# A change to a kernel

A Trainium2 kernel in Tile. Each change is traced through the code before it is run; then its result is given, and at the end why.

## The inputs

From the reference program:

~~~python
kernel_name = 'mk_gnn_preln_d2_gnn_r8_11e7a7'
~~~

The reference program's inputs, by name, type and shape:

~~~text
x: float32 [6250, 128]
src: int32 [200000]
dst: int32 [200000]
edge_attr_4: float32 [200000, 4]
edge_attr_8: float32 [200000, 8]
L0_gnn_W1: float32 [128, 64]
L0_gnn_al1: float32 [4, 16]
L0_gnn_ar1: float32 [4, 16]
L0_gnn_b1: float32 [64]
L0_gnn_W2: float32 [64, 128]
L0_gnn_al2: float32 [1, 128]
L0_gnn_ar2: float32 [1, 128]
L0_gnn_b2: float32 [128]
L1_gnn_W_lin0_feat: float32 [32, 32]
L1_gnn_W_lin1_feat: float32 [32, 32]
L1_gnn_W_lin0_self: float32 [32, 32]
L1_gnn_W_lin1_self: float32 [32, 32]
L1_gnn_W_mlp1: float32 [8, 64]
L1_gnn_W_mlp2: float32 [64, 64]
L1_gnn_W_tp: float32 [4, 64, 32]
L1_gnn_Wf0: float32 [64, 32]
L1_gnn_Wf1: float32 [64, 32]
~~~

## The kernel

This version passes the check below. Parts that the changes do not touch are left out, as marked.

~~~python
import math
from collections import deque
from contextlib import ExitStack
import concourse.bass as bass
import concourse.tile as tile
from concourse import mybir
from concourse.bass import ds
from concourse.masks import make_identity
from concourse._compat import with_exitstack
F32 = mybir.dt.float32
BF16 = mybir.dt.bfloat16
F32R = mybir.dt.float32r
I32 = mybir.dt.int32
I16 = mybir.dt.int16
AF = mybir.ActivationFunctionType
OP = mybir.AluOpType
AX = mybir.AxisListType
SP = mybir.EngineType.SP
PSUM = bass.MemoryType.PSUM
DRAM = bass.MemoryType.DRAM
P = 128
SB = 8
GROUPS = ((0, 8), (8, 8), (16, 8), (24, 8), (32, 2))
K = 34
CAP = P * K
W = 2
WCAP = 128
WSEG = 160
# ... lines 29 to 37 stand in the diff
STEEP = 2.0 ** 60
SPREAD = 60.0
SLOPE = 0.2
EPS = 1e-5
# ... lines 42 to 48 stand in the diff
    NB = -(-N // P)
    FULL = N // P
    REST = N - FULL * P
    HD = W1.shape[1]
    H1, DH = al1.shape
    HID, MUL = Wtp.shape[1], Wtp.shape[2]
    NRAD = attr8.shape[1]
    NCHUNK = E // (GP * GK)
    assert NCHUNK * GP * GK == E and E >= CAP and E % (GP * SEG) == 0
    assert D == P and D == 4 * MUL and 2 * HID == P
    ROWT = E // GP
    NPR = SB // 2
    WB = P // W
    NSW = NB * WB
    NC = -(-NSW // P)
    NKEY = NB * W
    NQ = 4
# ... lines 66 to 72 stand in the diff
    const = ctx.enter_context(tc.tile_pool(name="const", bufs=1))
    dram = ctx.enter_context(tc.tile_pool(name="dram", bufs=1, space=DRAM))
    work = ctx.enter_context(tc.tile_pool(name="work", bufs=2))
    ps_acc = ctx.enter_context(tc.tile_pool(name="ps_acc", bufs=1, space=PSUM))
    ps_one = ExitStack()
# ... lines 78 to 83 stand in the diff
        return ps_sm.tile([P, 512], F32, tag="small", name="small")
    def quad():
        return small().rearrange("p (j c) -> p j c", j=4)
    def bank():
        return ps_bank.tile([P, 512], F32, tag="small" if ps_bank is ps_sm else "bank", name="bank")
    def whole():
        return ps_acc.tile([P, 512], F32, tag="acc", name="whole")
    ident = const.tile([P, P], F32, name="ident")
    make_identity(nc, ident)
    slot = slot_s = const.tile([P, P], F32, name="slot")
    nc.gpsimd.iota(slot, pattern=[[1, P]], base=0, channel_multiplier=0,
                   allow_small_or_imprecise_dtypes=True)
    starts = const.tile([P, NB + 1], F32, name="starts")
    nc.gpsimd.iota(starts, pattern=[[P, NB + 1]], base=0, channel_multiplier=0,
                   allow_small_or_imprecise_dtypes=True)
    own = const.tile([P, 1], F32, name="own")
    nc.gpsimd.iota(own, pattern=[[0, 1]], base=0, channel_multiplier=1,
                   allow_small_or_imprecise_dtypes=True)
    own_start = const.tile([P, 1], F32, name="own_start")
    nc.gpsimd.iota(own_start, pattern=[[0, 1]], base=0, channel_multiplier=P,
                   allow_small_or_imprecise_dtypes=True)
    own_w = const.tile([P, NC], F32, name="own_w")
    nc.gpsimd.iota(own_w, pattern=[[W * P, NC]], base=0, channel_multiplier=W,
                   allow_small_or_imprecise_dtypes=True)
    ones = const.tile([P, 1], F32, name="ones")
    nc.vector.memset(ones, 1.0)
    eps = const.tile([P, 1], F32, name="eps")
    nc.vector.memset(eps, EPS)
    def load_x():
        nc.vector.memset(xt[:, FULL, :], 0.0)
        for b in range(0, FULL, 8):
            n = min(8, FULL - b)
            (nc.scalar, nc.sync)[b // 8 % 2].dma_start(
                xt[:, b:b + n, :], x[b * P:(b + n) * P, :].rearrange("(b p) f -> p b f", p=P))
        nc.scalar.dma_start(xt[:REST, FULL, :], x[FULL * P:, :])
    mid = ctx.enter_context(tc.tile_pool(name="mid", bufs=1))
# ... lines 120 to 227 stand in the diff
            skip_runtime_bounds_check_because="first is clamped to this range where it is computed")
    srcw = pool.tile([P, NB, K], I32, name="srcw")
    dstw = pool.tile([P, NB, K], F32, name="dstw")
    raw_dst = {}
    def load_window(b):
        r = window_start(b)
        nc.sync.dma_start(srcw[:, b, :], src[ds(r, CAP)].rearrange("(p k) -> p k", p=P))
        raw_dst[b] = work.tile([P, K], I32, name="dsti", bufs=AHEAD)
        nc.sync.dma_start(raw_dst[b], dst[ds(r, CAP)].rearrange("(p k) -> p k", p=P))
    def shift_window(b):
# ... lines 238 to 245 stand in the diff
            for j in range(n):
                norm_stats(mv[:, j, :], b0 + j)
        sd = pool.tile([P, n], F32, name=f"sd{n}")
        nc.scalar.activation(sd, mv[:, :, 1], AF.Sqrt, bias=eps)
        scale = pool.tile([P, n], F32, name=f"scale{n}")
        nc.vector.reciprocal(scale, sd)
        bias = pool.tile([P, n], F32, name=f"bias{n}")
        nc.vector.scalar_tensor_tensor(bias, mv[:, :, 0], -1.0, scale, op0=OP.mult, op1=OP.mult)
        return scale, bias
    def transposed(srcs, rows, evict):
        ps = bank().rearrange("p (j c) -> p j c", j=4)
        for j, s in enumerate(srcs):
            nc.tensor.transpose(ps[:rows, j, :], s, ident)
        t = work.tile([P, 4, P], F32, name="transp")
        evict(t[:rows, :len(srcs), :], ps[:rows, :len(srcs), :])
        return t
    def gather(G, table, idx, n):
        for c in range(n):
            nc.gpsimd.indirect_dma_start(
                out=G[:, c, :], out_offset=None, in_=table,
                in_offset=bass.IndirectOffsetOnAxis(ap=idx[:, c:c + 1], axis=0))
# ... lines 267 to 311 left out
        pt = quad()
# ... lines 313 to 347 left out
        si = work.tile([P, GK], I32, name="si")
        di = work.tile([P, GK], I32, name="dgi")
# ... lines 350 to 362 left out
        ps = small()
# ... lines 364 to 370 left out
        nc.vector.tensor_scalar(wide, wide, SPREAD, None, op0=OP.is_gt)
# ... lines 372 to 376 left out
    def once_more(pool, gath, table, R, er, H, again, some, each, then):
# ... lines 378 to 380 left out
        base = pool.tile([P, 1], F32, name="base")
# ... lines 382 to 388 left out
        with tc.If(flag_of(some[0:1, 0:1]) > 0):
            with tc.For_i(0, NB, 1) as b:
                with tc.If(flag_of(again[0:1, ds(b, 1)]) > 0):
# ... lines 392 to 401 left out
                    with tc.For_i(0, NCHUNK, 1) as i:
                        si, di = load_chunk(i)
# ... lines 404 to 418 left out
    def shares(fin, g, acc, n, H):
# ... lines 420 to 423 left out
        nc.vector.tensor_tensor(g.rearrange("p n (h d) -> p n h d", h=H),
                                acc[:, :, :HD].rearrange("p n (h d) -> p n h d", h=H),
                                inv[:, :n, :, None].to_broadcast([P, n, H, d]), op=OP.mult)
    def rows_of(table, b0, n):
        return table[b0 * P:(b0 + n) * P, :].rearrange("(b p) f -> p b f", p=P)
    ext1 = const.tile([D, HD + 2 * H1], F32, name="ext1")
    w1t = transposed([w1_sb], HD, nc.vector.tensor_copy)
    ps = small()
# ... lines 432 to 445 stand in the diff
    table2 = dram.tile([NB * P, R2], F32, name="table2")
    table3 = dram.tile([NB * P, D], F32, name="table3")
    xtd = dram.tile([NB * P, D], F32, name="xtd")
    counts = [dram.tile([NQ, P, NB * QN], BF16, name=f"counts{b}") for b in range(NB)]
    rhs2d = dram.tile([P, NB, 2, C2], BF16, name="rhs2d")
    er2 = mid.tile([P, NB, 1], F32, name="er2")
# ... lines 452 to 454 left out
    slot_k = pool.tile([P, P, 2], BF16, name="slot_k")
    nc.gpsimd.iota(slot_k, pattern=[[1, P], [0, 2]], base=0, channel_multiplier=0,
                   allow_small_or_imprecise_dtypes=True)
    slot_b = pool.tile([P, P], BF16, name="slot_b")
    nc.gpsimd.iota(slot_b, pattern=[[1, P]], base=0, channel_multiplier=0,
                   allow_small_or_imprecise_dtypes=True)
# ... lines 461 to 526 stand in the diff
    ps_dn = ps_one.enter_context(tc.tile_pool(name="ps_dn", bufs=1, space=PSUM))
    slots = ps_one.enter_context(tc.tile_pool(name="ps_slots", bufs=1, space=PSUM)).tile([P, 512], F32, name="slots")
    nc.vector.tensor_copy(slots[:, :P], slot_k.rearrange("p k j -> p (k j)").bitcast(F32))
    nc.vector.tensor_copy(slots[:, P:P + P // 2], slot_b.bitcast(F32))
    slot_k = slots[:, :P].bitcast(BF16).rearrange("p (k j) -> p k j", j=2)
    slot = slots[:, P:P + P // 2].bitcast(BF16)
    b1_sb = const.tile([P, HD], F32, name="b1_sb")
# ... lines 534 to 564 stand in the diff
    HW = 4 * C1 + 1
    rhs1 = [dram.tile([P, NB, HW], BF16, name=f"rhs1{q}") for q in range(H1 // 2)]
    deg1 = pool.tile([P, DENSE1], F32, name="deg1")
    def fill_rhs1(b0, n):
        t = dn.tile([P, HS, R1], F32, tag="some", name="t1c", bufs=1)
        nc.sync.dma_start(t[:, :n], rows_of(table1, b0, n))
        for q in range(H1 // 2):
            x = dn.tile([P, HS, 2, 2, DH + 1], F32, name="x1", bufs=1)
            for j in range(2):
                for h in range(2):
                    g = 2 * q + h
                    xh = x[:, :n, h, j if h == 0 else 1 - j]
                    ex = t[:, :n, HD + (1 + j) * H1 + g:HD + (1 + j) * H1 + g + 1]
                    nc.vector.tensor_tensor(xh[..., :DH], t[:, :n, g * DH:(g + 1) * DH], ex.to_broadcast([P, n, DH]),
                                            op=OP.mult)
                    nc.vector.tensor_copy(xh[..., DH:], ex)
            r = dn.tile([P, HS, HW], BF16, name="rc")
            nc.vector.memset(r[:, :, 2 * C1:2 * C1 + 1], 1.0)
            for h in range(2):
                rh = r[:, :n, h * (2 * C1 + 1):h * (2 * C1 + 1) + 2 * C1].rearrange("p b (f s) -> p b f s", s=3)
                xh = x[:, :n, h].rearrange("p b j d -> p b (j d)")
                nc.scalar.copy(rh[..., 0], xh)
                nc.vector.tensor_tensor(xh, xh, rh[..., 0], op=OP.subtract)
                nc.scalar.copy(rh[..., 1], xh)
# ... lines 589 to 612 stand in the diff
        fetched[c] = run
# ... lines 614 to 620 stand in the diff
        nc.vector.tensor_scalar(key, di, own_w[:, c:c + 1], None, op0=OP.subtract)
        nc.vector.scalar_tensor_tensor(far, key, -1.0, key, op0=OP.add, op1=OP.mult)
        nc.vector.scalar_tensor_tensor(key, hi, float(W), key, op0=OP.mult, op1=OP.add)
        nc.vector.scalar_tensor_tensor(key, far, 1e4, key, op0=OP.mult, op1=OP.add)
        nc.vector.tensor_scalar(hi, si, P - 1, None, op0=OP.bitwise_and)
        lo = far
        nc.vector.tensor_copy(lo, hi)
        m = min(P, NSW - c * P)
        ps = quad()
        for j, v in enumerate((lo, key)):
            nc.tensor.transpose(ps[:, j, :m], v[:m, :], ident[:m, :m])
        t = cut.tile([P, 2, P], BF16, name="turned", bufs=2)
        nc.scalar.copy(t[:, :, :m], ps[:, :2, :m])
        return t
    gath = one.enter_context(tc.tile_pool(name="gath", bufs=6))
    build = one.enter_context(tc.tile_pool(name="build", bufs=2))
    written = set()
    def count(b, quarter):
# ... lines 639 to 642 left out
        for j, (o, m) in enumerate(((lo, P), (ky, NKEY))):
            shape = [P, WQ // 2, m, 2]
# ... lines 645 to 672 left out
        ps = small()
        for j in range(n):
            nc.tensor.matmul(ps[:, 2 * j:2 * j + 2], gt[:HD, j, :], ext2, start=True, stop=True)
        ps = ps[:, :2 * n].rearrange("p (b j) -> p b j", j=2)
        bs = ds(b0, n)
# ... lines 678 to 684 left out
        el = fin.tile([P, 4, 1], F32, name="elc")
# ... lines 686 to 703 left out
        ps = small()
# ... lines 705 to 713 left out
    def dense1():
# ... lines 715 to 726 left out
        for b0, q in passes:
# ... lines 728 to 744 left out
                    up = pool.tile([P, LONG], BF16, tag="row", name="up1", bufs=3)[:, :HS * 4 * P].rearrange(
                        "p (h a) -> p h a", h=HS)
# ... lines 747 to 765 left out
            def end(b0=b0, q=q, sums=sums, total=total):
# ... lines 767 to 772 left out
                for k in range(4):
# ... lines 774 to 777 left out
                    for h in range(2):
                        c = h * (C1 + 1)
                        nc.vector.tensor_reduce(s2[:, k, h], turned[:, 0, c:c + C1].rearrange("p (f s) -> p f s", s=3),
                                                axis=AX.X, op=OP.add)
                    nc.vector.tensor_reduce(v[:, k].rearrange("p h j d -> p h (j d)"),
                                            turned[:, 1:3, :2 * C1].rearrange("p h (f s) -> p h f s", s=3),
                                            axis=AX.X, op=OP.add)
                    if q == 0:
                        nc.vector.tensor_copy(deg1[:, b0 - NG + k:b0 - NG + k + 1], turned[:, 0, C1:C1 + 1])
                for h in range(2):
# ... lines 788 to 790 left out
                    for j in range(2):
                        nc.vector.tensor_tensor(vh[j], vh[j],
                                                pq[:, b0:b0 + 4, j * H1 + g:j * H1 + g + 1].to_broadcast([P, 4, DH + 1]),
                                                op=OP.mult)
                    nc.vector.tensor_add(total[:, :, g * DH:(g + 1) * DH], vh[0][..., :DH], vh[1][..., :DH])
                    nc.vector.tensor_add(total[:, :, HD + g:HD + g + 1], vh[0][..., DH:], vh[1][..., DH:])
                if q == H1 // 2 - 1:
                    finish1(b0, 4, total)
            yield [end]
    split = NG // (P // WB) * (P // WB)
    order = [*range(split, NB), *range(split)]
# ... lines 802 to 808 stand in the diff
    late, kept1 = deque(), {}
    def step(new):
        while late:
            late.popleft()()
        late.extend(new)
    def counting(cb, quarter):
        c = chunks.index(cb * WB // P) + 1
        if quarter == 0 and c < NC and chunks[c] not in tables:
            tables[chunks[c]] = cut_windows(chunks[c])
# ... lines 818 to 820 left out
    def attending(b, s, n, oht):
# ... lines 822 to 827 left out
        def end():
            if b % 4 == 0:
                kept1["sums"] = fin.tile([P, 4, HD + H1], F32, name="sums1", bufs=2)
            acc, sums = kept1["acc"], kept1["sums"]
            nc.scalar.copy(sums[:, b % 4, :], acc[:, :HD + H1])
            nc.vector.tensor_add(sums[:, b % 4, :], sums[:, b % 4, :], acc[:, HD + H1:])
            if b % 4 == 3 or b == NG - 1:
                finish1(b // 4 * 4, b % 4 + 1, sums[:, :b % 4 + 1, :])
        scatter = attend(G, dstw[:, b, s:s + n], n, oht[:, s:s + n, :], pq3[:, b].rearrange("p j s -> p (j s)"), H1,
                         acc_of, s == 0, s + n == K)
# ... lines 838 to 851 stand in the diff
            shift_window(b + AHEAD - 1)
        oht = node_hot(low)
        for q, (s, n) in enumerate(GROUPS):
# ... lines 855 to 874 stand in the diff
                if more:
                    step(next(behind, []))
                    more -= 1
                if todo and len(todo) >= more // 2:
                    step(counting(*todo.popleft()))
# ... lines 880 to 882 left out
    for b in range(NG + AHEAD - 1, NB):
# ... lines 884 to 896 left out
    xt = ctx.enter_context(tc.tile_pool(name="xt", bufs=1)).tile([P, NB, D], F32, name="xt")
    tiles = ctx.enter_context(tc.tile_pool(name="tiles", bufs=1))
# ... lines 899 to 905 left out
        raw = dstc.bitcast(I32)
# ... lines 907 to 922 left out
        ps = small()
# ... lines 924 to 938 left out
    with tc.tile_pool(name="att2", bufs=1) as pool, tc.tile_pool(name="dense", bufs=2) as dense, \
# ... lines 940 to 989 left out
        for b0 in range(0, NB, 2):
# ... lines 991 to 1029 left out
            for k in range(n):
                b = b0 + k
                nc.vector.tensor_reduce(parts[:, k], acc[:, k, :, :3 * R2].rearrange("p j (s f) -> p j f s", s=3),
                                        axis=AX.X, op=OP.add)
# ... lines 1034 to 1044 left out
        def all2():
            load_inputs()
            for b0 in range(0, NB, 4):
                deque(finish2(b0, min(4, NB - b0)), 0)
        def keep2(b, tot):
            nc.vector.tensor_copy(acc2[:, ds(b, 1), :], tot)
        once_more(pool, dense, table2, R2, er2, 1, again, some, keep2, all2)
    cw = ctx.enter_context(tc.tile_pool(name="cw", bufs=2))
    ps_two.close()
    ps_big = ctx.enter_context(tc.tile_pool(name="ps_big3", bufs=2, space=PSUM))
    ps_kept = ctx.enter_context(tc.tile_pool(name="ps_kept", bufs=1, space=PSUM))
# ... lines 1056 to 1062 stand in the diff
    nc.scalar.activation(wo_sb[:, :, MUL:].rearrange("p h (u i) -> p h i u", i=3),
                         wf_sb[:, :, MUL:].rearrange("p h (i u) -> p h i u", i=3), AF.Copy, scale=sin)
    def hidden(n, a8t):
        npr = min(n, NPR)
        rows = NRAD if n <= NPR else 2 * NRAD
        x = a8t[:rows]
        for j, (w, size) in enumerate(((wm1_sb[:rows], NRAD), (wm2_sb, HID))):
            ph = ps_kept.tile([P, 4 * P], F32, tag="layer", name="layer")[:, :npr * P]
            keep(nc.tensor.matmul(ph, w, x[:, :npr * P], start=True, stop=True))
# ... lines 1072 to 1076 left out
    def weigh(n, hid, pw):
        for j in range(min(n, NPR)):
            for c in range(j, n, NPR):
                half = slice(c // NPR * HID, (c // NPR + 1) * HID)
# ... lines 1081 to 1098 left out
        w1 = cw.tile([P, SB, MUL], F32, name="w1", bufs=1)
# ... lines 1100 to 1135 left out
        ps = yield
# ... lines 1137 to 1141 left out
        ps = yield
# ... lines 1143 to 1149 left out
    with tc.tile_pool(name="conv", bufs=1) as pool, tc.tile_pool(name="gath3", bufs=6) as gath:
# ... lines 1151 to 1154 left out
        def close(c):
            a = cw.tile([P, 2, 2 * D], F32, name="acc3")
            keep(nc.scalar.copy(a.rearrange("p s f -> p (s f)"), state["acc"]))
            state["sums"] = [a[:, j] for j in range(2)]
            xb = cw.tile([P, D], F32, name="xb")
            nc.sync.dma_start(xb, xtd[ds(first_node(c), P), :])
            ending = finish3(state["sums"], xb, out[ds(first_node(c), P), :])
            next(ending)
            todo.extend([ending, ending])
# ... lines 1164 to 1212 left out
        for _ in range(3):
            next(second, None)
        oh = hots(0)
        rows = fetch(0)
# ... lines 1217 to 1245 left out
        base = pool.tile([P, 1], F32, name="base")
# ... lines 1247 to 1286 left out
_NAMES = ['x', 'src', 'dst', 'edge_attr_4', 'edge_attr_8',
# ... lines 1288 to 1290 left out
def kernel(**inputs):
# ... lines 1292 to 1295 left out
    arrays, args = {}, []
    for name in _NAMES:
        a = np.ascontiguousarray(inputs[name])
        arrays[f"in_{name}"] = a
        args.append(nc.dram_tensor(f"in_{name}", a.shape, mybir.dt.from_np(a.dtype), kind="ExternalInput").ap())
    src, dst, attr4, attr8 = [np.asarray(arrays[f"in_{name}"]) for name in _NAMES[1:5]]
    shape = tuple(np.asarray(inputs['x']).shape)
    e = src.shape[0]
    n_tiles = -(-e // P)
    def in_tiles(a, fill):
        a = np.concatenate([a, np.full((n_tiles * P - e,) + a.shape[1:], fill, a.dtype)])
# ... lines 1307 to 1315 stand in the diff
        gnn_kernel(tc, *args)
    r = run_bass_kernel_spmd(nc, [arrays], core_ids=[0])
    return r.results[0]["out_x"]
~~~

## The check

Each version is built for the chip and then run in the instruction-level simulator with its race detector on. The run must end, and the outputs must be finite and agree with the reference within bounds. A version can fail by a data race, a semaphore race, a deadlock, NaN or inf, wrong values, a read of memory that it has not written, or a refusal by the build. The simulator fills memory that was never written with NaN and refuses most reads of bytes that still belong to an earlier tile. Tile gives a tile its slot at its first write; tiles of one tag take their slots in the order in which the code first writes them, while other ready work may be reordered; a deadlock over slots is found when the kernel is built.

## Change 1, to the kernel above

~~~diff
--- before.py
+++ after.py
@@ -29,9 +29,8 @@
 WSTEP = 16
 HS = 7
 CT, LT = 24, 40
-LAG = 3
 AHEAD = 4
-DENSE1, LAG_D = 16, 7
+DENSE1, LAG_D, AFTER, AFTER_D = 16, 4, 3, 20
 GP, GK, GSB = 125, 16, 4
 SEG = 40
 FAR = 1.0e30
@@ -42,7 +41,8 @@
 @with_exitstack
 def gnn_kernel(ctx: ExitStack, tc: tile.TileContext, x, src, dst, attr4, attr8,
                W1, al1, ar1, b1, W2, al2, ar2, b2,
-               Wl0, Wl1, Ws0, Ws1, Wm1, Wm2, Wtp, Wf0, Wf1, src_t, dst_t, attr4_t, attr8_t, out):
+               Wl0, Wl1, Ws0, Ws1, Wm1, Wm2, Wtp, Wf0, Wf1, src_t, dst_t, attr4_t, attr8_t, runs,
+               a1_w, a2_w, lin_w, wm1_w, wm2_w, wtp_w, wf_w, out):
     nc = tc.nc
     N, D = x.shape
     E = src.shape[0]
@@ -66,7 +66,8 @@
     QN = P // NQ
     WQ, WBANK = WB // NQ, 4
     assert W == 2 and WCAP == P and WQ % WBANK == 0 and WBANK * NKEY <= 512
-    NROW = (E - WCAP) // WSTEP + 1
+    NROW = runs.shape[0]
+    assert NROW == (E - WCAP) // WSTEP + 1
     NT = src_t.shape[1]
     NCH = -(-NT // CT)
     assert NB % HS == 0 and ROWT % WSEG == 0 and REST and HD == P // 2 and (E - WCAP) % WSTEP == 0
@@ -78,6 +79,7 @@
     ps_sm = ps_one.enter_context(tc.tile_pool(name="ps_sm", bufs=2, space=PSUM))
     ps_pre = ExitStack()
     ps_bank = ps_pre.enter_context(tc.tile_pool(name="ps_bank", bufs=2, space=PSUM))
+    keep = tc.keep_in_program_order
     def big():
         return ps_big.tile([P, 8, P], F32, tag="big", name="big")
     def small():
@@ -120,108 +122,124 @@
     gen = ctx.enter_context(tc.tile_pool(name="gen", bufs=1))
     one = ExitStack()
     pool = one.enter_context(tc.tile_pool(name="att1", bufs=1))
-    fin = one.enter_context(tc.tile_pool(name="fin1", bufs=1))
-    aw = one.enter_context(tc.tile_pool(name="aw", bufs=2))
     seek = ExitStack()
     pre = seek.enter_context(tc.tile_pool(name="pre1", bufs=1))
     xt = pre.tile([P, NB, D], F32, name="xt0")
-    df = seek.enter_context(tc.tile_pool(name="df", bufs=1)).tile([GP, ROWT + 1], F32, name="df")
-    listed = ExitStack()
-    find = listed.enter_context(tc.tile_pool(name="find", bufs=1))
-    both = []
-    for name, v in (("di", dst), ("si", src)):
-        t = find.tile([GP, ROWT + WCAP], I32, name=name)
-        nc.vector.memset(t[:, ROWT:], NB * P)
-        rows = v.rearrange("(p t) -> p t", p=GP)
-        nc.sync.dma_start(t[:, :ROWT], rows)
-        nc.sync.dma_start(t[:GP - 1, ROWT:], rows[1:, :WCAP])
-        both.insert(0, t)
+    find = seek.enter_context(tc.tile_pool(name="find", bufs=1))
+    di = find.tile([GP, ROWT + 1], I32, name="di")
+    nc.vector.memset(di[:, ROWT:], NB * P)
+    rows = dst.rearrange("(p t) -> p t", p=GP)
+    nc.sync.dma_start(di[:, :ROWT], rows)
+    nc.sync.dma_start(di[:GP - 1, ROWT:], rows[1:, :1])
+    def load_weights(*pairs):
+        tiles = []
+        for name, w in pairs:
+            tiles.append(const.tile(list(w.shape), F32, name=name))
+            nc.sync.dma_start(tiles[-1], w)
+        return tiles
     w1_sb = const.tile([D, HD], F32, name="w1_sb")
     nc.scalar.dma_start(w1_sb, W1)
+    a1_sb = const.tile([HD, 2 * H1], F32, name="a1_sb")
+    nc.scalar.dma_start(a1_sb, a1_w)
     load_x()
-    w2_sb = const.tile([HD, D], F32, name="w2_sb")
-    nc.scalar.dma_start(w2_sb, W2)
-    a1_sb = const.tile([HD, 2 * H1], F32, name="a1_sb")
-    nc.vector.memset(a1_sb, 0.0)
-    for j, a in ((0, al1), (1, ar1)):
-        for h in range(H1):
-            nc.scalar.dma_start(a1_sb[h * DH:(h + 1) * DH, j * H1 + h:j * H1 + h + 1],
-                                a[h:h + 1, :].rearrange("o d -> d o"))
-    a2_sb = const.tile([D, 2], F32, name="a2_sb")
-    for j, a in ((0, al2), (1, ar2)):
-        nc.scalar.dma_start(a2_sb[:, j:j + 1], a.rearrange("o d -> d o"))
     first_i = const.tile([1, NB], I32, name="first_i")
     over = const.tile([1, NB], F32, name="over")
     falls_at_all = const.tile([1, NB], F32, name="falls_at_all")
     n_edges = const.tile([1, NB], F32, name="n_edges")
     wfirst = const.tile([P, NC], I32, name="wfirst")
-    runs = dram.tile([NROW, 2, WCAP], I16, name="runs")
-    di = both[1]
-    nc.vector.tensor_copy(df, di[:, :ROWT + 1])
-    falls = find.tile([GP, ROWT], F32, tag="row", name="falls")
-    nc.vector.tensor_tensor(falls, df[:, :ROWT], df[:, 1:], op=OP.is_gt)
-    fall = find.tile([GP, 1], F32, name="fall")
-    nc.vector.tensor_reduce(fall, falls, axis=AX.X, op=OP.max)
+    wstarts = find.tile([GP, NC * P], I16, name="wstarts")
+    nc.gpsimd.iota(wstarts, pattern=[[W, NC * P]], base=0, channel_multiplier=0,
+                   allow_small_or_imprecise_dtypes=True)
+    ones_b = find.tile([GP, 1], BF16, name="ones_b")
+    nc.vector.memset(ones_b, 1.0)
+    df = find.tile([GP, ROWT + 1], F32, name="df")
+    dlow = dram.tile([E], BF16, name="dlow")
+    wseg = pool.tile([P, NC], F32, name="wseg")
+    wseg_i = pool.tile([P, NC], I32, name="wseg_i")
+    NSEG = ROWT // WSEG
+    ps_seek = ps_pre.enter_context(tc.tile_pool(name="ps_seek", bufs=1, space=PSUM))
+    pcount = ps_seek.tile([P, 512], F32, name="pcount")
+    def segments(i0, i1):
+        for i in range(i0, i1):
+            below = find.tile([GP, NC * P], BF16, name="belowc", bufs=2)
+            keep(nc.vector.tensor_scalar(below, wstarts, df[:, i * WSEG:i * WSEG + 1], None, op0=OP.is_gt))
+            for c in range(NC):
+                keep(nc.tensor.matmul(pcount[:, c:c + 1], below[:, c * P:(c + 1) * P], ones_b, start=i + c == 0,
+                                      stop=i == NSEG - 1 and c == NC - 1))
+    def window_segments():
+        keep(nc.vector.tensor_scalar(wseg, pcount[:, :NC], -1.0, 0.0, op0=OP.add, op1=OP.max))
+        keep(nc.vector.tensor_copy(wseg_i, wseg))
+    NQS = NC // 5
+    assert NC % NQS == 0
+    wparts = {}
+    wfound = pool.tile([P, NC], F32, name="wfound")
+    def fetch_parts(q):
+        part = find.tile([P, NQS, WSEG], I32, name="wpart_i", bufs=2)
+        for j in range(NQS):
+            nc.gpsimd.indirect_dma_start(
+                out=part[:, j, :], out_offset=None, in_=dst.rearrange("(s t) -> s t", t=WSEG),
+                in_offset=bass.IndirectOffsetOnAxis(ap=wseg_i[:, q * NQS + j:q * NQS + j + 1], axis=0))
+        wparts[q] = part
+    def count_parts(q):
+        less = find.tile([P, NQS, WSEG], F32, name="wpart")
+        cs = slice(q * NQS, (q + 1) * NQS)
+        keep(nc.vector.tensor_tensor(less, wparts.pop(q), own_w[:, cs, None].to_broadcast([P, NQS, WSEG]), op=OP.is_lt))
+        keep(nc.vector.tensor_reduce(wfound[:, cs], less, axis=AX.X, op=OP.add))
+    def window_rows():
+        keep(nc.vector.scalar_tensor_tensor(wfound, wseg, float(WSEG), wfound, op0=OP.mult, op1=OP.add))
+        keep(nc.vector.tensor_scalar(wfound, wfound, float(E - WCAP), None, op0=OP.min))
+        keep(nc.vector.tensor_copy(wfirst, wfound))
+        keep(nc.vector.tensor_scalar(wfirst, wfirst, WSTEP.bit_length() - 1, None, op0=OP.logical_shift_right))
     NS = ROWT // SEG
-    below = find.tile([GP, NB + 1, NS], F32, name="below")
-    nc.vector.tensor_tensor(below, df[:, 0:ROWT:SEG][:, None, :].to_broadcast([GP, NB + 1, NS]),
-                            starts[:GP, :, None].to_broadcast([GP, NB + 1, NS]), op=OP.is_lt)
     nbelow = find.tile([GP, NB + 1], F32, name="nbelow")
-    nc.vector.tensor_reduce(nbelow, below, axis=AX.X, op=OP.add)
-    ps = small()
-    nc.tensor.matmul(ps[:NB + 1, 0:1], nbelow, ones[:GP], start=True, stop=True)
-    nc.tensor.matmul(ps[:NB + 1, 1:2], fall.to_broadcast([GP, NB + 1]), ones[:GP], start=True, stop=True)
     seg = find.tile([NB + 1, 1], F32, name="seg")
-    nc.vector.tensor_scalar(seg, ps[:NB + 1, 0:1], -1.0, 0.0, op0=OP.add, op1=OP.max)
-    seg_i = find.tile([NB + 1, 1], I32, name="seg_i")
-    nc.vector.tensor_copy(seg_i, seg)
+    found = find.tile([NB + 1, 2], F32, name="found")
     part_i = find.tile([NB + 1, SEG], I32, name="part_i")
-    nc.gpsimd.indirect_dma_start(
-        out=part_i, out_offset=None, in_=dst.rearrange("(s t) -> s t", t=SEG),
-        in_offset=bass.IndirectOffsetOnAxis(ap=seg_i[:, 0:1], axis=0))
-    part = find.tile([NB + 1, SEG], F32, name="part")
-    nc.vector.tensor_copy(part, part_i)
-    nc.vector.tensor_scalar(part, part, own_start[:NB + 1], None, op0=OP.is_lt)
-    found = find.tile([NB + 1, 2], F32, name="found")
-    nc.vector.tensor_reduce(found[:, 1:2], part, axis=AX.X, op=OP.add)
-    nc.vector.scalar_tensor_tensor(found[:, 0:1], seg, float(SEG), found[:, 1:2], op0=OP.mult, op1=OP.add)
-    nc.vector.tensor_copy(found[:, 1:2], ps[:NB + 1, 1:2])
-    pr = small()
-    for j in range(2):
-        nc.tensor.matmul(pr[:1, j * P:j * P + NB + 1], found[:, j:j + 1], ident[:NB + 1, :NB + 1],
-                         start=True, stop=True)
-    ends = find.tile([1, 2, NB + 1], F32, name="ends")
-    nc.vector.tensor_copy(ends, pr[:1, :2 * P].rearrange("o (j b) -> o j b", j=2)[:, :, :NB + 1])
-    first = find.tile([1, NB], F32, name="first")
-    nc.vector.tensor_scalar(first, ends[:, 0, :NB], float(E - CAP), None, op0=OP.min)
-    nc.vector.tensor_copy(first_i, first)
-    nc.vector.tensor_sub(over, ends[:, 0, 1:], first)
-    nc.vector.tensor_scalar(over, over, float(CAP), None, op0=OP.is_gt)
-    nc.vector.tensor_scalar(falls_at_all, ends[:, 1, :NB], 0.5, None, op0=OP.is_gt)
-    nc.vector.tensor_tensor(over, over, falls_at_all, op=OP.max)
-    nc.vector.tensor_sub(n_edges, ends[:, 0, 1:], ends[:, 0, :NB])
-    raws = []
-    LONG = max(ROWT + WCAP, HS * 4 * P)
-    for t in both:
-        raw = pool.tile([P, LONG], BF16, tag="row", name="raw", bufs=3)[:GP, :ROWT + WCAP].bitcast(I16)
-        nc.scalar.copy(raw, t)
-        raws.append(raw)
-    low_i = find.tile([GP, ROWT], I32, tag="row", name="low_i")
-    nc.vector.tensor_scalar(low_i, di[:, :ROWT], P - 1, None, op0=OP.bitwise_and)
-    low = find.tile([GP, ROWT], BF16, name="low")
-    nc.vector.tensor_copy(low, low_i)
-    dlow = dram.tile([E], BF16, name="dlow")
-    nc.sync.dma_start(dlow.rearrange("(p t) -> p t", p=GP), low)
-    listed.close()
-    def write_runs(i, n):
-        per = ROWT // WSTEP
-        j, i, n = i * 2 // n, i % (n // 2), n // 2
-        ends = [(GP - 1) * i // n, (GP - 1) * (i + 1) // n]
-        for p0, p1, m in [(*ends, per)] + [(GP - 1, GP, NROW - (GP - 1) * per)] * (i == n - 1):
-            a = raws[j][p0:p1, :]
-            nc.scalar.dma_start(
-                runs[p0 * per:p0 * per + (p1 - p0) * m, j, :].rearrange("(p r) t -> p r t", r=m),
-                bass.AP(tensor=a.tensor, offset=a.offset, ap=[a.ap[0], [WSTEP, m], [1, WCAP]]))
+    def block_segments():
+        below = find.tile([GP, NB + 1, NS], F32, name="below")
+        keep(nc.vector.tensor_tensor(below, df[:, 0:ROWT:SEG][:, None, :].to_broadcast([GP, NB + 1, NS]),
+                                     starts[:GP, :, None].to_broadcast([GP, NB + 1, NS]), op=OP.is_lt))
+        keep(nc.vector.tensor_reduce(nbelow, below, axis=AX.X, op=OP.add))
+        ps = small()
+        keep(nc.tensor.matmul(ps[:NB + 1, 0:1], nbelow, ones[:GP], start=True, stop=True))
+        keep(nc.vector.tensor_scalar(seg, ps[:NB + 1, 0:1], -1.0, 0.0, op0=OP.add, op1=OP.max))
+        seg_i = find.tile([NB + 1, 1], I32, name="seg_i")
+        keep(nc.vector.tensor_copy(seg_i, seg))
+        nc.gpsimd.indirect_dma_start(
+            out=part_i, out_offset=None, in_=dst.rearrange("(s t) -> s t", t=SEG),
+            in_offset=bass.IndirectOffsetOnAxis(ap=seg_i[:, 0:1], axis=0))
+    def block_firsts():
+        part = find.tile([NB + 1, SEG], F32, name="part")
+        keep(nc.vector.tensor_copy(part, part_i))
+        keep(nc.vector.tensor_scalar(part, part, own_start[:NB + 1], None, op0=OP.is_lt))
+        keep(nc.vector.tensor_reduce(found[:, 1:2], part, axis=AX.X, op=OP.add))
+        keep(nc.vector.scalar_tensor_tensor(found[:, 0:1], seg, float(SEG), found[:, 1:2], op0=OP.mult, op1=OP.add))
+        pr = small()
+        keep(nc.tensor.matmul(pr[:1, :NB + 1], found[:, 0:1], ident[:NB + 1, :NB + 1], start=True, stop=True))
+        ends = find.tile([1, NB + 1], F32, name="ends")
+        keep(nc.vector.tensor_copy(ends, pr[:1, :NB + 1]))
+        first = find.tile([1, NB], F32, name="first")
+        keep(nc.vector.tensor_scalar(first, ends[:, :NB], float(E - CAP), None, op0=OP.min))
+        keep(nc.vector.tensor_copy(first_i, first))
+        keep(nc.vector.tensor_sub(over, ends[:, 1:], first))
+        keep(nc.vector.tensor_scalar(over, over, float(CAP), None, op0=OP.is_gt))
+        keep(nc.vector.tensor_sub(n_edges, ends[:, 1:], ends[:, :NB]))
+    def find_falls():
+        falls = find.tile([GP, ROWT], F32, name="falls")
+        nc.vector.tensor_tensor(falls, df[:, :ROWT], df[:, 1:], op=OP.is_gt)
+        fall = find.tile([GP, 1], F32, name="fall")
+        nc.vector.tensor_reduce(fall, falls, axis=AX.X, op=OP.max)
+        ps = small()
+        nc.tensor.matmul(ps[:1, :NB], ones[:GP], fall.to_broadcast([GP, NB]), start=True, stop=True)
+        nc.vector.tensor_scalar(falls_at_all, ps[:1, :NB], 0.5, None, op0=OP.is_gt)
+        nc.vector.tensor_tensor(over, over, falls_at_all, op=OP.max)
+    def low_parts():
+        low_i = find.tile([GP, ROWT], I32, name="low_i")
+        keep(nc.vector.tensor_scalar(low_i, di[:, :ROWT], P - 1, None, op0=OP.bitwise_and))
+        low = find.tile([GP, ROWT], BF16, name="low")
+        keep(nc.scalar.copy(low, low_i))
+        nc.sync.dma_start(dlow.rearrange("(p t) -> p t", p=GP), low)
+    LONG = HS * 4 * P
     def window_start(b):
         return nc.values_load(
             first_i[0:1, b:b + 1], engines=[SP], min_val=0, max_val=E - CAP,
@@ -238,8 +256,8 @@
         nc.vector.tensor_scalar(dstw[:, b, :], raw_dst.pop(b), -float(b * P), None, op0=OP.add)
     def norm_stats(mv, b):
         st = work.tile([P, 6], F32, name="bnst")
-        nc.vector.bn_stats(st, xt[:, b, :])
-        nc.vector.bn_aggr(mv, st)
+        keep(nc.vector.bn_stats(st, xt[:, b, :]))
+        keep(nc.vector.bn_aggr(mv, st))
     def norm_coefs(pool, b0, n, mv=None):
         if mv is None:
             mv = pool.tile([P, n, 2], F32, name=f"mv{n}")
@@ -432,14 +450,6 @@
     nc.tensor.matmul(ps[:D, :2 * H1], w1t[:HD, 0, :], a1_sb, start=True, stop=True)
     nc.vector.tensor_copy(ext1[:, :HD], w1_sb)
     nc.vector.tensor_copy(ext1[:, HD:], ps[:D, :2 * H1])
-    pw = small()
-    nc.tensor.transpose(pw[:D, :HD], w2_sb, ident[:HD, :HD])
-    w2t = work.tile([D, HD], F32, name="w2t")
-    nc.vector.tensor_copy(w2t, pw[:D, :HD])
-    ps = small()
-    nc.tensor.matmul(ps[:HD, :2], w2t, a2_sb, start=True, stop=True)
-    ext2 = const.tile([HD, 2], F32, name="ext2")
-    nc.vector.tensor_copy(ext2, ps[:HD, :2])
     R1, R2 = HD + 3 * H1, HD + 1
     C2 = 3 * R2 + 1
     table1 = dram.tile([NB * P, R1], F32, name="table1")
@@ -461,66 +471,132 @@
     pq3 = pool.tile([P, NB, 2 * H1, 3], BF16, name="pq3")
     er1 = pool.tile([P, NB, H1], F32, name="er1")
     t1 = pre.tile([P, NB, R1], F32, name="t1")
-    H0 = NB // 8 * 4
-    mv = pre.tile([P, NB - H0, 2], F32, name="mv")
     el = pre.tile([P, NB, H1], F32, name="el")
-    written = deque((H0 // 2 // 4 * 4, H0, (H0 + NB) // 8 * 4, NB))
-    b_out = 0
-    scale, bias = norm_coefs(pre, 0, H0)
-    co = [(scale[:, j:j + 1], bias[:, j:j + 1]) for j in range(H0)]
-    for b0 in range(0, NB, 4):
+    def coefs(b0, n, mv):
+        sd = pre.tile([P, n], F32, name=f"sd{b0}")
+        keep(nc.scalar.activation(sd, mv[:, :, 1], AF.Sqrt, bias=eps))
+        yield
+        scale = pre.tile([P, n], F32, name=f"scale{b0}")
+        keep(nc.vector.reciprocal(scale, sd))
+        bias = pre.tile([P, n], F32, name=f"bias{b0}")
+        keep(nc.vector.scalar_tensor_tensor(bias, mv[:, :, 0], -1.0, scale, op0=OP.mult, op1=OP.mult))
+        for j in range(n):
+            co[b0 + j] = scale[:, j:j + 1], bias[:, j:j + 1]
+    def stats(i):
+        b0, n = 8 * i, 8 if i < NB // 8 - 1 else NB - 8 * i
+        mv = pre.tile([P, n, 2], F32, name=f"mv{i}")
+        for j in range(n):
+            norm_stats(mv[:, j, :], b0 + j)
+        c = coefs(b0, n, mv)
+        next(c)
+        return c
+    co = {}
+    w = HD + 2 * H1
+    def features(b0):
         bs = range(b0, min(b0 + 4, NB))
         hs = []
         for b in bs:
-            h = work.tile([P, D], F32, name="h", bufs=4)
-            nc.scalar.activation(h, xt[:, b, :], AF.Relu, bias=co[b][1], scale=co[b][0])
+            h = pre.tile([P, D], F32, name="hp", bufs=8)
+            keep(nc.scalar.activation(h, xt[:, b, :], AF.Relu, bias=co[b][1], scale=co[b][0]))
             hs.append(h)
-        if b0 < H0:
-            for j in range((NB - H0) * b0 // H0, (NB - H0) * (b0 + 4) // H0):
-                norm_stats(mv[:, j, :], H0 + j)
-        if b0 + 4 == H0:
-            scale, bias = norm_coefs(pre, H0, NB - H0, mv)
-            co += [(scale[:, j:j + 1], bias[:, j:j + 1]) for j in range(NB - H0)]
-        ht = transposed(hs, D, nc.vector.tensor_copy)
+        yield
+        pt = bank().rearrange("p (j c) -> p j c", j=4)
+        for j, h in enumerate(hs):
+            keep(nc.tensor.transpose(pt[:, j, :], h, ident))
+        yield
+        ht = work.tile([P, 4, P], F32, name="transp")
+        keep(nc.scalar.copy(ht[:, :len(hs), :], pt[:, :len(hs), :]))
+        yield
         ps = small()
-        w = HD + 2 * H1
         for j in range(len(bs)):
-            nc.tensor.matmul(ps[:, j * w:(j + 1) * w], ht[:, j, :], ext1, start=True, stop=True)
+            keep(nc.tensor.matmul(ps[:, j * w:(j + 1) * w], ht[:, j, :], ext1, start=True, stop=True))
+        yield
         ps = ps[:, :len(bs) * w].rearrange("p (b f) -> p b f", f=w)
-        nc.scalar.copy(t1[:, b0:b0 + len(bs), :HD + H1], ps[:, :, :HD + H1])
-        nc.vector.tensor_copy(er1[:, b0:b0 + len(bs), :], ps[:, :, HD + H1:])
-        while written and H0 <= b0 + 4 and written[0] <= b0 + len(bs):
-            c = slice(b_out, written.popleft())
-            nc.vector.tensor_scalar(el[:, c], t1[:, c, HD:HD + H1], SPREAD, -SPREAD, op0=OP.min, op1=OP.max)
-            nc.scalar.activation(t1[:, c, HD + H1:HD + 2 * H1], el[:, c], AF.Exp)
-            nc.scalar.activation(t1[:, c, HD + 2 * H1:], el[:, c], AF.Exp, scale=SLOPE)
-            nc.sync.dma_start(rows_of(table1, c.start, c.stop - c.start), t1[:, c])
-            b_out = c.stop
+        keep(nc.scalar.copy(t1[:, b0:b0 + len(bs), :HD + H1], ps[:, :, :HD + H1]))
+        keep(nc.vector.tensor_copy(er1[:, b0:b0 + len(bs), :], ps[:, :, HD + H1:]))
+        yield
+    def write_table(b0, b1):
+        c = slice(b0, b1)
+        keep(nc.vector.tensor_scalar(el[:, c], t1[:, c, HD:HD + H1], SPREAD, -SPREAD, op0=OP.min, op1=OP.max))
+        keep(nc.scalar.activation(t1[:, c, HD + H1:HD + 2 * H1], el[:, c], AF.Exp))
+        keep(nc.scalar.activation(t1[:, c, HD + 2 * H1:], el[:, c], AF.Exp, scale=SLOPE))
+        nc.sync.dma_start(rows_of(table1, b0, b1 - b0), t1[:, c])
+    gens = [features(b0) for b0 in range(0, NB, 4)]
+    def through(k):
+        for d in range(5):
+            if 0 <= k - d < len(gens):
+                next(gens[k - d])
+    c0 = stats(0)
+    keep(nc.vector.tensor_copy(df, di))
+    deque(c0, 0)
+    c1 = stats(1)
+    through(0)
+    segments(0, 1)
+    through(1)
+    deque(c1, 0)
+    segments(1, 5)
+    c2 = stats(2)
+    through(2)
+    through(3)
+    segments(5, 6)
+    deque(c2, 0)
+    segments(6, NSEG)
+    window_segments()
+    for q in range(2):
+        fetch_parts(q)
+    c3 = stats(3)
+    through(4)
+    through(5)
+    block_segments()
+    deque(c3, 0)
+    c4 = stats(4)
+    through(6)
+    through(7)
+    block_firsts()
+    deque(c4, 0)
+    c5 = stats(5)
+    through(8)
+    count_parts(0)
+    fetch_parts(2)
+    deque(c5, 0)
+    low_parts()
+    through(9)
+    write_table(0, 24)
+    through(10)
+    count_parts(1)
+    fetch_parts(3)
+    through(11)
+    through(12)
+    count_parts(2)
+    fetch_parts(4)
+    through(13)
+    write_table(24, 40)
+    through(14)
+    through(15)
+    through(16)
+    write_table(40, NB)
     pq = pool.tile([P, NB, 2 * H1], F32, name="pq")
     node_factors(pq, er1, H1)
     split3(pre, pq3, pq, [P, NB, 2 * H1])
+    for q in range(3, 5):
+        count_parts(q)
+    window_rows()
     sel1 = pool.tile([P, NB, H1], F32, name="sel1")
     nc.vector.tensor_scalar(sel1, t1[:, :, HD:HD + H1], STEEP, None, op0=OP.mult)
     wide1 = widely(pool, t1[:, :, HD:HD + H1])
-    find = seek.enter_context(tc.tile_pool(name="wfind", bufs=1))
-    wstarts = find.tile([GP, NC * P], I16, name="wstarts")
-    nc.gpsimd.iota(wstarts, pattern=[[W, NC * P]], base=0, channel_multiplier=0,
-                   allow_small_or_imprecise_dtypes=True)
-    ones_b = find.tile([GP, 1], BF16, name="ones_b")
-    nc.vector.memset(ones_b, 1.0)
-    NS = ROWT // WSEG
+    find_falls()
+    w2_sb, a2_sb = load_weights(("w2_sb", W2), ("a2_sb", a2_w))
+    pw = small()
+    nc.tensor.transpose(pw[:D, :HD], w2_sb, ident[:HD, :HD])
+    w2t = work.tile([D, HD], F32, name="w2t")
+    nc.vector.tensor_copy(w2t, pw[:D, :HD])
     ps = small()
-    for i in range(NS):
-        below = find.tile([GP, NC * P], BF16, name="belowc", bufs=2)
-        nc.vector.tensor_scalar(below, wstarts, df[:, i * WSEG:i * WSEG + 1], None, op0=OP.is_gt)
-        for c in range(NC):
-            nc.tensor.matmul(ps[:, c:c + 1], below[:, c * P:(c + 1) * P], ones_b, start=i + c == 0,
-                             stop=i == NS - 1 and c == NC - 1)
-    wseg = pool.tile([P, NC], F32, name="wseg")
-    nc.vector.tensor_scalar(wseg, ps[:, :NC], -1.0, 0.0, op0=OP.add, op1=OP.max)
-    wseg_i = pool.tile([P, NC], I32, name="wseg_i")
-    nc.vector.tensor_copy(wseg_i, wseg)
+    nc.tensor.matmul(ps[:HD, :2], w2t, a2_sb, start=True, stop=True)
+    ext2 = const.tile([HD, 2], F32, name="ext2")
+    nc.vector.tensor_copy(ext2, ps[:HD, :2])
     seek.close()
+    fin = one.enter_context(tc.tile_pool(name="fin1", bufs=1))
+    aw = one.enter_context(tc.tile_pool(name="aw", bufs=2))
     ps_pre.close()
     ps_bank = ps_sm
     ps_pe = ps_one.enter_context(tc.tile_pool(name="ps_pe", bufs=1, space=PSUM))
@@ -534,31 +610,10 @@
     nc.scalar.dma_start(b1_sb, bass.AP(tensor=b1.tensor, offset=b1.offset, ap=[[0, P], [1, HD]]))
     b2_sb = const.tile([P, D], F32, name="b2_sb")
     nc.scalar.dma_start(b2_sb, bass.AP(tensor=b2.tensor, offset=b2.offset, ap=[[0, P], [1, D]]))
-    lin = const.tile([D, 2 * D], F32, name="lin")
-    nc.vector.memset(lin, 0.0)
-    for j, (w0, w1) in enumerate(((Wl0, Wl1), (Ws0, Ws1))):
-        for q in range(4):
-            nc.scalar.dma_start(lin[q * MUL:(q + 1) * MUL, j * D + q * MUL:j * D + (q + 1) * MUL],
-                                w1 if q else w0)
-    wm1_sb = const.tile([2 * NRAD, 2 * HID], F32, name="wm1_sb")
-    nc.vector.memset(wm1_sb, 0.0)
-    for j in range(2):
-        nc.scalar.dma_start(wm1_sb[j * NRAD:(j + 1) * NRAD, j * HID:(j + 1) * HID], Wm1)
-    wm2_sb = const.tile([2 * HID, 2 * HID], F32, name="wm2_sb")
-    nc.vector.memset(wm2_sb, 0.0)
-    wtp_sb = const.tile([2 * HID, 4, MUL], F32, name="wtp_sb")
-    for j in range(2):
-        half = slice(j * HID, (j + 1) * HID)
-        nc.scalar.dma_start(wm2_sb[half, half], Wm2)
-        nc.scalar.dma_start(wtp_sb[half], Wtp.rearrange("p x u -> x p u"))
+    lin, wm1_sb, wm2_sb, wtp_sb, wf_sb = load_weights(
+        ("lin", lin_w), ("wm1_sb", wm1_w), ("wm2_sb", wm2_w), ("wtp_sb", wtp_w), ("wf_sb", wf_w))
     nc.vector.tensor_scalar(wtp_sb[:, 0:3, :], wtp_sb[:, 0:3, :], 1.0 / math.sqrt(HID), None, op0=OP.mult)
     nc.vector.tensor_scalar(wtp_sb[:, 3, :], wtp_sb[:, 3, :], 1.0 / math.sqrt(3.0 * HID), None, op0=OP.mult)
-    wf_sb = const.tile([4 * MUL, 2, 4 * MUL], F32, name="wf_sb")
-    nc.vector.memset(wf_sb, 0.0)
-    for h in range(2):
-        for i in range(4):
-            nc.scalar.dma_start(wf_sb[i * MUL:(i + 1) * MUL, h, i * MUL:(i + 1) * MUL],
-                                (Wf1 if i else Wf0)[h * MUL:(h + 1) * MUL, :])
     NG = NB - DENSE1
     dn = one.enter_context(tc.tile_pool(name="dn", bufs=2))
     C1 = 3 * (DH + 1)
@@ -589,24 +644,9 @@
                 nc.vector.tensor_tensor(rh[..., 2], xh, rh[..., 1], op=OP.subtract)
             nc.sync.dma_start(rhs1[q][:, b0:b0 + n], r[:, :n])
     cut = one.enter_context(tc.tile_pool(name="cut", bufs=1))
-    def seek_windows():
-        wfound = pool.tile([P, NC], F32, name="wfound")
-        for c in range(NC):
-            part = cut.tile([P, WSEG], I32, name="wpart_i", bufs=2)
-            nc.gpsimd.indirect_dma_start(
-                out=part, out_offset=None, in_=dst.rearrange("(s t) -> s t", t=WSEG),
-                in_offset=bass.IndirectOffsetOnAxis(ap=wseg_i[:, c:c + 1], axis=0))
-            yield
-            less = cut.tile([P, WSEG], F32, name="wpart")
-            nc.vector.tensor_scalar(less, part, own_w[:, c:c + 1], None, op0=OP.is_lt)
-            nc.vector.tensor_reduce(wfound[:, c:c + 1], less, axis=AX.X, op=OP.add)
-        nc.vector.scalar_tensor_tensor(wfound, wseg, float(WSEG), wfound, op0=OP.mult, op1=OP.add)
-        nc.vector.tensor_scalar(wfound, wfound, float(E - WCAP), None, op0=OP.min)
-        nc.vector.tensor_copy(wfirst, wfound)
-        nc.vector.tensor_scalar(wfirst, wfirst, WSTEP.bit_length() - 1, None, op0=OP.logical_shift_right)
     fetched = {}
     def fetch_run(c):
-        run = cut.tile([P, 2, WCAP], I16, name="run", bufs=2)
+        run = cut.tile([P, 2, WCAP], I32, name="run", bufs=2)
         nc.gpsimd.indirect_dma_start(
             out=run.rearrange("p j t -> p (j t)"), out_offset=None, in_=runs.rearrange("n j t -> n (j t)"),
             in_offset=bass.IndirectOffsetOnAxis(ap=wfirst[:, c:c + 1], axis=0))
@@ -614,7 +654,7 @@
     def cut_windows(c):
         run = fetched.pop(c)
         si, di = run[:, 0, :], run[:, 1, :]
-        hi = cut.tile([P, WCAP], I16, name="hi")
+        hi = cut.tile([P, WCAP], I32, name="hi")
         nc.vector.tensor_scalar(hi, si, 7, None, op0=OP.logical_shift_right)
         key = cut.tile([P, WCAP], F32, name="key")
         far = cut.tile([P, WCAP], F32, name="far")
@@ -802,7 +842,6 @@
     steps = [(b, quarter) for b in order for quarter in range(NQ)]
     chunks = list(dict.fromkeys(b * WB // P for b in order))
     tables = {}
-    seeking = seek_windows()
     behind = dense1()
     n_dense = DENSE1 // 4 * (H1 // 2) * (2 + 2 * (NB // HS))
     done = taken = 0
@@ -838,14 +877,13 @@
         return [scatter, end] if s + n == K else [scatter]
     for b in range(AHEAD):
         load_window(b)
+    for c in chunks[:2]:
+        fetch_run(c)
     for b in range(AHEAD):
         shift_window(b)
     low = load_low(0)
+    tables[chunks[0]] = cut_windows(chunks[0])
     for b in range(NG):
-        if b == LAG - 1:
-            deque(seeking, 0)
-        if b == LAG:
-            tables[chunks[0]] = cut_windows(chunks[0])
         if b + AHEAD < NB:
             load_window(b + AHEAD)
         if b:
@@ -855,20 +893,12 @@
             step(attending(b, s, n, oht))
             if q == 2 and b + 1 < NG:
                 low = load_low(b + 1)
-            if b < LAG - 1:
-                for _ in range(2):
-                    next(seeking, None)
-            if b + 1 < LAG:
-                write_runs(b * len(GROUPS) + q, (LAG - 1) * len(GROUPS))
-            if b == 1 or b == 2 and q < NB // HS - len(GROUPS):
-                fill_rhs1(((b - 1) * len(GROUPS) + q) * HS, HS)
-            if b == LAG - 1 and q == 3:
-                for c in chunks[:2]:
-                    fetch_run(c)
-            due = len(steps) * ((b - LAG) * K + s + n) // ((NG - LAG) * K)
+            if b == 0 or b == 1 and q < NB // HS - len(GROUPS):
+                fill_rhs1((b * len(GROUPS) + q) * HS, HS)
+            due = min(len(steps), len(steps) * (b * K + s + n) // ((NG - AFTER) * K))
             todo = deque(steps[done:max(done, due)])
             done = max(done, due)
-            due = n_dense * ((b - LAG_D) * K + s + n) // ((NG - LAG_D) * K)
+            due = min(n_dense, n_dense * ((b - LAG_D) * K + s + n) // ((NG - LAG_D) * K - AFTER_D))
             more = max(0, due - taken)
             taken = max(taken, due)
             while todo or more:
@@ -1056,7 +1086,6 @@
     kept = ps_kept.tile([P, 4 * P], F32, name="kept")
     slot = kept[:, :P]
     nc.vector.tensor_copy(slot, slot_s)
-    keep = tc.keep_in_program_order
     wo_sb = cw.tile([4 * MUL, 2, D], F32, name="wo_sb", bufs=1)
     sin = math.sin(math.pi / 8.0) / math.sqrt(2.0 * MUL) / math.sqrt(20.0)
     nc.scalar.activation(wo_sb[:, :, :MUL], wf_sb[:, :, :MUL], AF.Copy, scale=sin)
@@ -1307,9 +1336,33 @@
         return np.ascontiguousarray(np.swapaxes(a.reshape((n_tiles, P) + a.shape[1:]), 0, 1))
     by_row = np.zeros((attr8.shape[1], -(-n_tiles // SB) * SB * P), attr8.dtype)
     by_row[:, :e] = attr8.T
+    g = lambda name: np.asarray(arrays[f"in_{name}"])
+    views = [np.lib.stride_tricks.sliding_window_view(a, WCAP)[::WSTEP] for a in (src, dst)]
+    runs = np.ascontiguousarray(np.stack(views, axis=1))
+    heads, size = g("L0_gnn_al1").shape
+    a1_w = np.zeros((heads * size, 2 * heads), np.float32)
+    for j, a in enumerate((g("L0_gnn_al1"), g("L0_gnn_ar1"))):
+        for h in range(heads):
+            a1_w[h * size:(h + 1) * size, j * heads + h] = a[h]
+    a2_w = np.ascontiguousarray(np.stack([g("L0_gnn_al2")[0], g("L0_gnn_ar2")[0]], axis=1))
+    def diagonal(ws):
+        n, m = ws[0].shape
+        w = np.zeros((len(ws) * n, len(ws) * m), np.float32)
+        for i, a in enumerate(ws):
+            w[i * n:(i + 1) * n, i * m:(i + 1) * m] = a
+        return w
+    lin_w = np.concatenate([diagonal([g(f"L1_gnn_W_lin0_{k}")] + [g(f"L1_gnn_W_lin1_{k}")] * 3)
+                            for k in ("feat", "self")], axis=1)
+    wm1_w, wm2_w = [diagonal([g(f"L1_gnn_W_mlp{k}")] * 2) for k in (1, 2)]
+    wtp_w = np.concatenate([np.swapaxes(g("L1_gnn_W_tp"), 0, 1)] * 2, axis=0)
+    mul = g("L1_gnn_Wf0").shape[1]
+    wf_w = np.stack([diagonal([g("L1_gnn_Wf0")[h * mul:(h + 1) * mul]] + [g("L1_gnn_Wf1")[h * mul:(h + 1) * mul]] * 3)
+                     for h in range(2)], axis=1)
     for name, a in (("src_tiles", in_tiles(src, 0)), ("dst_tiles", in_tiles(dst, -(-shape[0] // P) * P)),
-                    ("attr_4_tiles", in_tiles(attr4, 0)), ("attr_8_rows", by_row)):
-        arrays[name] = a
+                    ("attr_4_tiles", in_tiles(attr4, 0)), ("attr_8_rows", by_row), ("runs", runs), ("a1_w", a1_w),
+                    ("a2_w", a2_w), ("lin_w", lin_w), ("wm1_w", wm1_w), ("wm2_w", wm2_w), ("wtp_w", wtp_w),
+                    ("wf_w", wf_w)):
+        a = arrays[name] = np.ascontiguousarray(a)
         args.append(nc.dram_tensor(name, a.shape, mybir.dt.from_np(a.dtype), kind="ExternalInput").ap())
     args.append(nc.dram_tensor("out_x", shape, F32, kind="ExternalOutput").ap())
     with tile.TileContext(nc) as tc:
~~~

### Trace

1. Hunks in order.
 - Constants: `LAG` goes, `LAG_D` becomes 4, and `AFTER`/`AFTER_D` are new.
 - Signature: takes `runs` and seven packed weights. `NROW` comes from `runs`.
 - `keep` is defined early.
 - Setup: `fin`/`aw` open later. `find` stays open in `seek`. Window search splits into `segments`, `window_segments`, `fetch_parts`, `count_parts`, `window_rows`, with bank `pcount`. Block search and falls become functions. `raws`/`write_runs` go.
 - `norm_stats` is kept in order.
 - The w2/ext2 work moves down.
 - Layer 1 features become a five-stage generator (`hp`, `bank`, `transp`, `small`).
 - Weight loads are single DMAs.
 - `seek_windows` goes; `run` and `hi` become I32.
 - Main loop: fetch and cut happen before it, with new `due` formulas.
 - Host: builds the packed arrays.

2. Which NB fits the literal schedule? `through(k)` runs stage d of generator k-d. The last call is k=16, so generator 12 is the last to finish, giving 13 generators and NB in 49..52. `NB % HS == 0` leaves 49. Then NC = ceil(49*64/128) = 25, NQS = 5, and `count_parts` covers q = 0..4. `stats(5)` has n = 49-40 = 9. These constants agree.

3. Are coefficients ready when stage 0 runs? c0 fills `co` 0..7 before `through(0)`, `through(1)`. c1 (8..15) precedes 2, 3. c2 (16..23) precedes 4, 5. c3 precedes 6, 7. c4 (32..39) precedes 8. c5 (40..48) precedes 9, 10. Every `co[b]` exists. Each generator has five yields and gets five `next`, so none raises StopIteration.

4. Does `write_table` read unwritten `t1`? `write_table(0, 24)` follows `through(9)`, where generator 5 finishes (blocks 20..23). `(24, 40)` follows `through(13)`, generator 9 (36..39). `(40, NB)` follows `through(16)`, generator 12, block 48. All columns of `t1[:, c, HD:HD+H1]` are written first.

5. Slots under a kept order. At `through(k)`, d=0 writes four `hp` while generator k-1 still holds four for its transposes at d=1: 8 of 8. `bank` at d=1 is taken while k-2's awaits its copy at d=2: 2 of 2, and k-3's was read in the previous call. `transp` at d=2 joins k-3's, read at d=3: 2 of 2. `small` at d=3 joins k-4's, read at d=4: 2 of 2. Nothing needs a release that is written later.

6. Does an extra `small()` break that? `block_segments` sits after `through(5)`, with only generator 2's bank outstanding. It takes the second and `keep(nc.vector.tensor_scalar(seg, ps...` reads it at once, before generator 3 needs a bank. `block_firsts` after `through(7)` is alike: `pr` is read by the `ends` copy. `find_falls` comes after the last generator, and first writes of one tag keep code order. No cycle found. `ps_acc` 1, `ps_sm` 2, `ps_bank` 2 and `ps_seek` 1 make at most 6 of 8 banks, before `ps_pre.close()`.

7. `pcount` as a long accumulation, interleaved with transposes. `start=i + c == 0` clears the bits of its bank once. Columns 1..24 then find clear bits and overwrite, and later i add, as the Trainium skill's PSUM page states. Other PE work goes to other tiles' banks. `belowc` has 2 slots; slice i+2 waits on matmuls of slice i, already issued. `window_segments` follows `segments(6, NSEG)`.

8. Window parts: `wpart_i` has 2 slots. Order is fetch 0, 1, count 0, fetch 2, count 1, fetch 3, count 2, fetch 4, count 3, 4. At most two are alive. Each part's five gathers fill all 5 columns of 160. `tensor_tensor(less, part I32, own_w F32 broadcast)` is a compare in fp32 of node numbers below 2^24, exact. The five reductions fill `wfound[:, 0:25]` before `window_rows`.

9. `df` is copied from `di`, whose column ROWT is memset and then loaded for 124 rows. `find_falls` multiplies `ones[:GP]` as stationary by `fall` broadcast as moving: output [1, 49], matching `ps[:1, :NB]`. Only the sign of the sum matters, and `over` is written in `block_firsts` earlier. `low_parts` writes all of `dlow` before `load_low(0)`.

10. `runs`: a sliding window of 128 with step 16 gives (E-128)//16+1 rows, satisfying the assert. The stack on axis 1 gives src at 0 and dst at 1, matching `si, di = run[:, 0, :], run[:, 1, :]`; formerly `insert(0)` gave si first as well. I32 shifts and masks stay integer into I32 `hi`. Growth is 1 KiB per `run` pair and 256 bytes for `hi`, against 1920 bytes of removed `wpart` tiles in `cut`.

11. Weights: `a1_w` rows h*DH.. column j*H1+h match the old loads. `a2_w` is [D, 2]. `lin_w` is four 32-blocks, twice: [128, 256]. `wm1_w`, `wm2_w` are two-block diagonals. `wtp_w` [128, 4, 32] is x-major, doubled. `wf_w` stacks h on axis 1 to [128, 2, 128]. The argument order equals the signature. Off-diagonal zeros replace the memsets.

12. Main loop: 196 count steps are spread over 30 blocks, starting at b=0 with `tables[chunks[0]]` cut and `chunks[1]` fetched. Do dense passes get their counts? NG=33, split=32, order 32, 33, ... Dense starts at b=4, with about 26 steps done. Blocks 33..36 need 20. Taking H1=4, 128 dense steps reach the second group of four after 32 steps, near b=11, with about 72 count steps done against 36 needed. The `min` caps stop overrun; dense ends at (b-4)*34+s+n = 966, inside b=32. `fill_rhs1` makes 5+2 = 7 calls of 7 blocks, finished in b=1, before dense. Does the shared tag `some` hold? Its other user is left out.

13. Space while `seek` is open: `find` with ROWT near 1600 is roughly 66 KiB, `pre` roughly 45 KiB; `fin` and `aw` no longer overlap it. The full total cannot be formed. `seek.close()` comes before `fin` opens, so nesting is last-in first-out. Whether `node_factors` or `widely` names `fin` or `aw` is left out.

14. `norm_stats` kept, also in later calls: only Vector order is pinned, and `bnst` is written and read in pairs, so its 2 slots suffice. How `keep` acts across `tc.If` bodies is not shown.

15. No printed line yields a fault. The riskiest new access is the `small` bank shared by the pipelined features and `block_segments`; it is closed by the immediate `seg` read before `through(6)`. Residual risk lies in space and left-out helpers. The forecast is a pass.

Verdict before the run: it passes the check (chance of passing: 82 in 100).

### Result

The version passed the check.

## Why change 1 passed

A near version read memory that it had not written, or went out of bounds:

~~~text
RuntimeError: Attempt to read data for sbuf tensor t1_220 (id: 45) accessed memory that's partially uninitialized
~~~

From that version to this one:

~~~diff
--- before.py
+++ after.py
@@ -561,6 +561,6 @@
     deque(c5, 0)
     low_parts()
+    through(9)
     write_table(0, 24)
-    through(9)
     through(10)
     count_parts(1)
~~~

`write_table(b0, b1)` reads `t1[:, c, HD:HD+H1]` and then sends `t1[:, c]` to DRAM. The columns up to `HD + H1`, which the clamp needs, are filled only in the last stage of `features`, by `keep(nc.scalar.copy(t1[:, b0:b0 + len(bs), :HD + H1], ...))`. `through(k)` advances generator `k - d` for d = 0..4, so generator g reaches that stage at `through(g + 4)`. Blocks 20..23 belong to generator 5 and are therefore written in `through(9)`. Here `through(9)` stands before `write_table(0, 24)`, so all 24 blocks are filled.

The near version had the two calls swapped. After `through(8)` only generators 0..4 had finished, that is blocks 0..19. The clamp of `el[:, c]` therefore read four blocks that no earlier instruction had written. Tile orders a read after writes already traced, and a write traced later cannot feed it. The message names `t1_220` as "partially uninitialized", which fits 20 of 24 blocks present. It does not name the instruction; the `tensor_scalar` into `el` is likely the first reader.

The deciding rule comes from the code's order together with the checker's refusal of unwritten bytes. The other two calls hold as well: `write_table(24, 40)` follows `through(13)`, where generator 9 ends, and `write_table(40, NB)` follows `through(16)`, where generator 12 ends.

On a chip. No chip run of this version is shown, and a pass in the simulator leaves that open.

The trace in hindsight. The forecast was right. Step 4 decided it: it tied `write_table(0, 24)` to generator 5 finishing in `through(9)`, the very order that the near version broke. Steps 2 and 3 supplied the generator count and the coefficients it relies on. Step 15 ranked the `small` bank as the riskiest access, while the near run shows the `t1` order to be just as fragile. The space total and the helpers `node_factors` and `widely` rested on left-out lines. The pass settles the doubts over space, the shared tag `some` and those helpers for the build and simulator only.

To carry over. When straight-line work is turned into a staged pipeline driven by hand-placed calls, compute for each bulk reader which call runs the last stage of the last block in its slice, and check that this call stands before the reader.
